# A change to a kernel

A Trainium2 kernel in raw Bass. Each change is traced through the code before it is run; then its result is given, and at the end why.

## The inputs

From the reference program:

~~~python
kernel_name = 'mk_gnn_resnorm_d4_gnn_r16_9bc49c'
~~~

The reference program's inputs, by name, type and shape:

~~~text
x: float32 [3125, 128]
src: int32 [50000]
dst: int32 [50000]
edge_attr_128: float32 [50000, 128]
edge_weight: float32 [50000]
L0_gnn_W1: float32 [128, 128]
L0_gnn_b1: float32 [128]
L0_gnn_W2: float32 [128, 128]
L0_gnn_b2: float32 [128]
L0_gnn_W3: float32 [128, 128]
L0_gnn_b3: float32 [128]
L1_gnn_weight_l: float32 [128, 128]
L1_gnn_weight_r: float32 [128, 128]
L1_gnn_att: float32 [1, 4, 32]
L1_gnn_bias: float32 [128]
L2_gnn_W_f: float32 [384, 128]
L2_gnn_b_f: float32 [128]
L2_gnn_W_s: float32 [384, 128]
L2_gnn_b_s: float32 [128]
L3_gnn_conv_W: float32 [10, 128, 128]
L3_gnn_conv_b: float32 [10, 128]
L3_gnn_ln_g: float32 [10, 128]
L3_gnn_ln_b: float32 [10, 128]
L3_gnn_res_W: float32 [128, 128]
L3_gnn_res_b: float32 [128]
L3_gnn_res_g: float32 [128]
L3_gnn_res_beta: float32 [128]
~~~

## The kernel

This version passes the check below. Parts that the changes do not touch are left out, as marked.

~~~python
import numpy as np
import concourse.bass as bass
from concourse import mybir
F32 = mybir.dt.float32
I32 = mybir.dt.int32
BF16 = mybir.dt.bfloat16
F32R = mybir.dt.float32r
ALU = mybir.AluOpType
ACT = mybir.ActivationFunctionType
AX = mybir.AxisListType
N = 3125
E = 50000
D = 128
# ... lines 14 to 58 left out
def constants(nc, c):
    s_c = c["sems"].take("constants_step")
    with nc.Block() as block:
        @block.gpsimd
# ... lines 63 to 92 left out
def edge_lanes(nc, c, d, x_src, x_dst, x_w, x, columns):
    from contextlib import ExitStack
    with ExitStack() as ctx:
        def sb(name, shape, dt=F32):
            return ctx.enter_context(nc.sbuf_tensor(name, shape, dt))
        def pb(name, shape, dt=F32):
            return ctx.enter_context(nc.psum_tensor(name, shape, dt))
# ... lines 100 to 134 left out
        earlier = c["dinv_b"][:, 2560:2688]
# ... lines 136 to 155 left out
        block = ctx.enter_context(nc.Block())
        @block.sync
# ... lines 158 to 165 left out
        @block.scalar
# ... lines 167 to 178 left out
        @block.gpsimd
# ... lines 180 to 218 left out
        @block.tensor
# ... lines 220 to 251 left out
        @block.vector
        def _(dve):
# ... lines 254 to 266 left out
            o.link(vec.tensor_tensor(node[:, 0, :, :], node[:, 1, :, :], own[:, 0, :].unsqueeze(2).to_broadcast([128, GC, G]), ALU.add))
# ... lines 268 to 314 left out
def build_adjacency(nc, c, d, stage, ly):
    from contextlib import ExitStack
    with ExitStack() as ctx:
        def sb(name, shape, dt=F32):
            return ctx.enter_context(nc.sbuf_tensor(name, shape, dt))
# ... lines 320 to 336 left out
        acc = ctx.enter_context(nc.psum_tensor("adjacency_sum", [128, BANKS, 512], F32))
        xacc = ctx.enter_context(nc.psum_tensor("extra_adjacency_sum", [128, 512], F32))
        xps = ctx.enter_context(nc.psum_tensor("extra_psum", [128, 512], F32))
# ... lines 340 to 351 left out
        block = ctx.enter_context(nc.Block())
# ... lines 353 to 356 left out
        @block.gpsimd
# ... lines 358 to 376 left out
        @block.vector
        def _(dve):
# ... lines 379 to 392 left out
            for n, (b, j, u) in enumerate(units):
# ... lines 394 to 396 left out
                if n not in byact:
                    vec.tensor_tensor(ohr[:, k, 0:m, 0:T], c["ramp"][:, 0:T].unsqueeze(1).to_broadcast([128, m, T]),
                                      tab[:, 0, g0:g0 + m].unsqueeze(2).to_broadcast([128, m, T]), ALU.is_equal)
# ... lines 400 to 428 left out
        @block.tensor
# ... lines 430 to 469 left out
        @block.scalar
# ... lines 471 to 511 left out
        @block.sync
# ... lines 513 to 526 left out
def shared_tensors(nc):
    def sb(name, shape, dt=F32):
        return nc.alloc_sbuf_tensor(name, shape, dt)
    return {
# ... lines 531 to 536 left out
        "att_by_head": sb("att_by_head", [128, HEADS]),
# ... lines 538 to 545 left out
HEADS, HF = 4, 32
SLOPE = 0.2
LOG_EXP = "natural_log_exp_and_others"
def scope(nc, stack):
    def sb(name, shape, dt=F32):
        return stack.enter_context(nc.sbuf_tensor(name, shape, dt))
    def pb(name, shape, dt=F32):
        return stack.enter_context(nc.psum_tensor(name, shape, dt))
# ... lines 554 to 558 left out
PQ = 4
# ... lines 560 to 565 left out
class EdgePath:
# ... lines 567 to 576 left out
        self.after = sb("pairs_up_to_tile", [NS - 1, 1])
# ... lines 578 to 595 left out
    def loads(self, act):
        cut, mid = 128 * 128 * (UTL - 1), 128 * (E // 128)
        act.wait_ge(self.s_pad, 1)
        for row, x, sem in ((self.dst_i, self.x_dst, self.s_ld), (self.src_i, self.x_src, self.s_ls)):
            act.dma_start(row[:, 0:UTL - 1, :], x[0:cut].rearrange("(t p e) -> p t e", p=128, e=128)).then_inc(sem, 16)
            act.dma_start(row[0:FULL, UTL - 1, :], x[cut:mid].rearrange("(p e) -> p e", e=128)).then_inc(sem, 16)
            act.dma_start(row[FULL:FULL + 1, UTL - 1, 0:LAST], x[mid:E].unsqueeze(0)).then_inc(sem, 16)
# ... lines 603 to 611 left out
    def pool(self, pool):
# ... lines 613 to 629 left out
        o.link(g.affine_select(out=by_head[:, :], in_=by_head[:, :], compare_op=ALU.is_ge, fill=0.0, base=0,
                               pattern=[[-HF, HEADS]], channel_multiplier=1))
        o.link(g.affine_select(out=by_head[:, :], in_=by_head[:, :], compare_op=ALU.is_ge, fill=0.0, base=HF - 1,
                               pattern=[[HF, HEADS]], channel_multiplier=-1))
# ... lines 634 to 736 left out
class Layers:
    def __init__(self, nc, c, ctx, tag, weights, vectors, norm, ring=None):
# ... lines 739 to 751 left out
    def take_weights(self):
        self.s_w = self.c["sems"].take(self.tag + "_weights_loaded")
# ... lines 754 to 763 left out
    def load_layer(self, eng, l):
        eng.dma_start(self.w[:, l, :], self.weights[l]).then_inc(self.s_w, 16)
        for r, v in enumerate(self.vectors):
            eng.dma_start(self.rows[r * self.L + l:r * self.L + l + 1, :], v[l].unsqueeze(0)).then_inc(self.s_w, 16)
# ... lines 768 to 862 left out
class NodesNorm:
    def __init__(self, nc, c, ctx, other, out):
# ... lines 865 to 870 left out
        self.spread = sb("out_square_sum", [T, 2, WIDE])
# ... lines 872 to 889 left out
    def scalar(self, act, j):
# ... lines 891 to 898 left out
        self.nc.scalar.activation(self.scale[:, j % 2, 0:k], self.spread[:, j % 2, 0:k], ACT.Ln, bias=self.eps[0:T, 0:1], scale=1.0 / D).then_inc(self.s_ln, 1)
# ... lines 900 to 904 left out
    def vector(self, dve, j):
# ... lines 906 to 912 left out
        vec.scalar_tensor_tensor(rows, self.total[:, j % 2, 0:k].unsqueeze(2).to_broadcast([T, k, D]), -1.0 / D, turned, ALU.mult, ALU.add).then_inc(self.s_c, 1)
# ... lines 914 to 916 left out
        vec.tensor_reduce(self.spread[:, j % 2, 0:k], self.sq[:, 0:k, :], AX.X, ALU.add).then_inc(self.s_v, 1)
        dve.wait_ge(self.s_dv, j + 1)
        vec.tensor_tensor(rows, rows, self.scale[:, j % 2, 0:k].unsqueeze(2).to_broadcast([T, k, D]), ALU.mult).then_inc(self.s_o, 1)
# ... lines 920 to 926 left out
class TablesTail:
    def __init__(self, nc, c, d, ctx, norm, weights, rows, room, path):
# ... lines 929 to 934 left out
        self.s_w, self.s_m, self.s_p, self.s_r, self.s_c = (c["sems"].take("gat_" + n) for n in (
# ... lines 936 to 939 left out
    def load(self, eng):
        for k, w in enumerate(self.weights):
            eng.dma_start(self.w[:, k * D:(k + 1) * D], w).then_inc(self.s_w, 16)
    def tensor(self, pe, j):
        if j == 0:
            pe.wait_ge(self.s_w, 32)
# ... lines 946 to 1040 left out
def gcn_layers(nc, c, d, ly, tail, path=None, branch=None, nodes=None, tables=None, head=None):
# ... lines 1042 to 1044 left out
    with ExitStack() as ctx:
# ... lines 1046 to 1078 left out
        block = ctx.enter_context(nc.Block())
        @block.sync
        def _(sp):
            if tables is not None:
                sp.wait_ge(c["dinv_stored"], 16)
                sp.dma_start(c["dinv_b"][:, :], d["dinv"].unsqueeze(0).to_broadcast([128, N])).then_inc(c["dinv_loaded"], 16)
# ... lines 1085 to 1098 left out
        @block.gpsimd
# ... lines 1100 to 1104 left out
        @block.tensor
        def _(pe):
            if head is None:
                pe.wait_ge(ly.s_w, ly.loads)
# ... lines 1109 to 1190 left out
        @block.scalar
# ... lines 1192 to 1234 left out
        @block.vector
        def _(dve):
# ... lines 1237 to 1240 left out
            if head is None:
                dve.wait_ge(ly.s_w, ly.loads)
# ... lines 1243 to 1245 left out
            if norm:
# ... lines 1247 to 1250 left out
                vec.tensor_tensor(w[:, :, :], w[:, :, :], wm[:, 1, :].unsqueeze(2).to_broadcast([128, L, D]), ALU.subtract).then_inc(s_cs, 1)
# ... lines 1252 to 1256 left out
            def scale(l, b):
# ... lines 1258 to 1260 left out
                vec.tensor_tensor(h[l % 2][:, s0:s0 + k, :], hp[0:T, m % 2, 0:k, :],
                                  c["dinv_n"][:, s0:s0 + k].unsqueeze(2).to_broadcast([T, k, D]), ALU.mult).then_inc(s_hs, 1)
# ... lines 1263 to 1292 left out
                if branch is not None:
                    branch.vector(dve, n)
                if nodes is not None and n > ended:
                    nodes.vector(dve, n - ended - 1)
                if norm:
                    dve.wait_ge(s_dv, n + 1)
                    if n >= 1:
                        dve.wait_ge(s_out, n)
                    vec.scalar_tensor_tensor(yb[:, 0:cols], yk, vecs[:, l:l + 1], sq[:, 0:cols], ALU.add, ALU.mult).then_inc(s_nm, 1)
                if n >= ended:
                    if n == ended and branch is not None:
                        dve.wait_ge(branch.s_x, NSP)
                    dve.wait_ge(s_out, n + 1)
                    if tables is not None:
                        tail.vector(dve, n - ended)
                        tables.vector(dve, n - ended)
                    if nodes is not None:
                        nodes.vector_sum(dve, n - ended)
            if nodes is not None:
                nodes.vector(dve, NSP - 1)
def four(nc, eng, table, b, top):
    return nc.values_load_multi_w_load_instructions(
        table[0:1, b * PQ:(b + 1) * PQ], engines=(eng.engine,), min_val=0, max_val=top,
        skip_runtime_bounds_check_because="a pair's tile is a count of NS - 1 comparisons, its unit the pair's place less that count")[1]
SB = 16
NSB = KP // SB
PER_SB = SB // PQ
BEHIND = PER_SB + 6
BRIDGE_AT = 30
HOLD = BEHIND + 6
def attention(nc, c, d, att, rows, acc, meanwhile):
    from contextlib import ExitStack
    with ExitStack() as ctx:
        sb, pb = scope(nc, ctx)
        HW = HF + 1
        SW = HEADS * HW
        L = PQ * 128
        NL = HEADS * SB
        att_c = sb("att_column", [128, 1])
        att_bd = c["att_by_head"]
        first = sb("superblock_first_node", [T, NSB])
        others = sb("superblock_other_nodes", [T, NSB])
        breaks = sb("lane_breaks", [NL, 3, 4, 128], BF16)
        passes = sb("lane_passes", [1, NSB, 2, HEADS, SB + 1], BF16)
        xj = sb("source_rows", [128, HOLD, PQ, D])
        dr = sb("att_node_rows", [T, 4, L], BF16)
        oht = sb("att_node_onehot_t", [T, 2, L], BF16)
        far = sb("node_distance", [128, PQ, T])
        oh = sb("att_node_onehot", [128, 4, PQ, T])
        low = sb("score_terms_sloped", [128, 2, L])
        u = sb("score_terms", [128, 3, L])
        sc_e = sb("scores", [128, NL])
        up = sb("max_so_far", [NL, 128])
        lane_top = sb("lane_segment_max", [NL, 128])
        ends = sb("lane_end_max", [1, 2, HEADS, SB + 1])
        NE = HEADS * (SB + 1)
        run = sb("max_along_lanes", [1, 2, 2 * NE + 4])
        beside = sb("max_beside_lane_row", [1, 2, NL])
        side = sb("max_beside_lane", [NL, 2])
        half = sb("segment_max_left", [NL, 128])
        top = sb("segment_max", [NL, 128])
        df = sb("score_less_max", [NL, 128])
        wt = sb("weights_by_lane", [NL, 128])
        fall = sb("max_change", [1, HEADS])
        drop = sb("max_change_guarded", [1, HEADS])
        keep = sb("carried_share", [1, HEADS])
        scale = sb("carried_scale", [T, HEADS])
        msg = sb("messages", [128, 2, PQ, HEADS, HW])
        p_z = pb("score_terms_psum", [128, 2, 512])
        p_s = pb("score_psum", [128, 2, 512])
        p_x = pb("lane_psum", [128, 512])
        p_w = pb("weight_psum", [128, 512])
        p_a = pb("pair_sum_psum", [128, 2, 512])
        p_T, p_r, p_c, p_k = p_x[0:NL, 0:128], p_x[0:1, 128:128 + 2 * NL], p_x[0:NL, 384:386], p_x[0:T, 388:388 + HEADS]
        names = ("inputs_loaded", "passes_ready", "att_ready", "first_spread", "first_ready", "sums_cleared", "onehot_t", "distance", "onehot",
                 "terms_sum", "terms_sloped", "terms", "scores", "scores_copied", "scores_turned", "max_so_far", "lane_max", "ends_turned", "ends_copied", "ends_run", "beside",
                 "change", "change_guarded", "side_turned", "side_copied", "left_max", "max", "less_max", "share", "share_spread", "scale",
                 "weights_by_lane", "weights", "weights_copied", "messages", "pair_sums", "rescaled", "node_sums", "halves_added")
        (s_in, s_ps, s_at, s_fs, s_fr, s_cl, s_oht, s_far, s_oh, s_z, s_lo, s_u, s_s, s_sc, s_T, s_up, s_lt, s_r, s_rc, s_rn, s_bd,
         s_fl, s_dp, s_c, s_cc, s_hf, s_tp, s_d, s_k, s_kk, s_sl, s_x, s_w, s_wc, s_msg, s_A, s_rs, s_O, s_hv) = (c["sems"].take("att_" + n) for n in names)
# ... lines 1373 to 1379 stand in the diff
        LATE, AHEAD = NPB + 2 - BEHIND, 2
        def sums(b):
            return p_z if b >= LATE and (b - LATE) % 2 == 0 else p_a
        @block.gpsimd
        def _(pool):
            for b in range(NPB):
                if b >= HOLD:
                    pool.wait_ge(s_msg, b - HOLD + 1)
                for q in range(PQ):
                    pool.indirect_dma_start(xj[:, b % HOLD, q, :], None, d["h_r"],
                                            bass.IndirectOffsetOnAxis(ap=c["pair_src"][:, b * PQ + q:b * PQ + q + 1], axis=0)).then_inc(s_g[b % HOLD], 16)
            for b in range(NPB - HOLD, NPB):
                pool.wait_ge(s_g[b % HOLD], 16 * PQ * (b // HOLD + 1))
            for s0, n in GROUPS:
                pool.wait_ge(s_O, min(NU + s0 + n, KP))
                nc.gpsimd.tensor_tensor(acc[:, 0, s0:s0 + n, :], acc[:, 0, s0:s0 + n, :], acc[:, 1, s0:s0 + n, :], ALU.add).then_inc(s_hv, 1)
            pool.wait_ge(s_hv, len(GROUPS))
        @block.sync
        def _(sp):
            with nc.allow_non_contiguous_dma(reason="one value to a partition"):
                sp.dma_start(att_c[:, :], att.rearrange("o h f -> (h f) o")).then_inc(s_in, 16)
            for b in range(NPB):
                k, s = b % 4, b // PER_SB
                if b == BRIDGE_AT:
                    meanwhile(sp)
                if b % PER_SB == 0:
                    if s >= 3:
                        sp.wait_ge(s_d, s - 2)
                    for h in range(HEADS):
                        sp.dma_start(breaks[h * SB:(h + 1) * SB, s % 3, :, :], d["breaks"][:, s * SB:(s + 1) * SB, :].rearrange("w j e -> j w e")
                                     ).then_inc(s_bk[s % 3], 16)
                if b >= 4:
                    sp.wait_ge(s_oht, b - 3)
                sp.dma_start(dr[:, k, :], d["pair_dst"][b * PQ:(b + 1) * PQ, :].rearrange("k e -> (k e)").unsqueeze(0).to_broadcast([T, L])
                             ).then_inc(s_dr[k], 16)
            for b in range(NPB - 4, NPB):
                sp.wait_ge(s_dr[b % 4], 16 * (b // 4 + 1))
            for s in range(NSB - 3, NSB):
                sp.wait_ge(s_bk[s % 3], 16 * HEADS * (s // 3 + 1))
        @block.tensor
        def _(pe):
            def terms(b):
                tile = four(nc, pe, c["pair_tile"], b, NS - 1)
                pe.wait_ge(s_oht, b + 1)
                pe.wait_ge(s_g[b % HOLD], 16 * PQ * (b // HOLD + 1))
                if b >= 2:
                    pe.wait_ge(s_u, b - 1)
                for q in range(PQ):
                    o = p_z[:, b % 2, q * 128:(q + 1) * 128]
                    nc.tensor.matmul(o, xj[:, b % HOLD, q, :], c["ident"][:, :], start=True, stop=False, is_transpose=True)
                    for p in range(PARTS):
                        m = nc.tensor.matmul(o, rows[:, p, bass.ds(tile[q], 1), :].rearrange("r o f -> r (o f)"), oht[:, b % 2, q * 128:(q + 1) * 128],
                                             start=False, stop=p == PARTS - 1)
                m.then_inc(s_z, 1)
            def scores(b):
                s = b // PER_SB
                pe.wait_ge(s_u, b + 1)
                if s >= 2:
                    pe.wait_ge(s_sc, s - 1)
                for q in range(PQ):
                    j = b % PER_SB * PQ + q
                    m = nc.tensor.matmul(p_s[:, s % 2, j:NL:SB], u[:, b % 3, q * 128:(q + 1) * 128], att_bd[:, :], start=True, stop=True)
                m.then_inc(s_s, 1)
            def turn_scores(s):
                pe.wait_ge(s_sc, s + 1)
                if s >= 1:
                    pe.wait_ge(s_sl, s)
                nc.tensor.transpose(p_T, sc_e[:, :], c["ident"][:, :]).then_inc(s_T, 1)
            def turn_ends(s):
                pe.wait_ge(s_lt, s + 1)
                nc.tensor.matmul(p_r[:, 0:NL], lane_top[:, 127:128], c["ident"][0:NL, 0:NL], start=True, stop=True)
                nc.tensor.matmul(p_r[:, NL:2 * NL], lane_top[:, 0:1], c["ident"][0:NL, 0:NL], start=True, stop=True).then_inc(s_r, 1)
            def turn_sides(s):
                pe.wait_ge(s_bd, s + 1)
                nc.tensor.matmul(p_c[:, 0:1], beside[0:1, 0, :], c["ones"][0:1, 0:1], start=True, stop=True)
                nc.tensor.matmul(p_c[:, 1:2], beside[0:1, 1, :], c["ones"][0:1, 0:1], start=True, stop=True
                                 ).then_inc(s_c, 1)
            def weights(s):
                pe.wait_ge(s_d, s + 1)
                pe.wait_ge(s_k, s + 1)
                nc.tensor.matmul(p_k, c["ones"][0:1, 0:T], keep[:, :], start=True, stop=True).then_inc(s_kk, 1)
# ... lines 1461 to 1466 stand in the diff
                pe.wait_ge(s_oh, b + 1)
                if b >= LATE:
                    pe.wait_ge(s_O, PQ * (b - 1))
                elif b >= 1:
                    pe.wait_ge(s_O, PQ * b)
                for q in range(PQ):
                    m = nc.tensor.matmul(sums(b)[0:T, q // 2, (q % 2) * SW:(q % 2 + 1) * SW], oh[:, b % 4, q, :],
                                         msg[:, b % 2, q, :, :].rearrange("p h f -> p (h f)"), start=True, stop=True)
                m.then_inc(s_A, 1)
            nc.tensor.matmul(p_x[0:T, 0:NSB], c["ones"][0:1, 0:T], c["pair_dst"][0:1, 0:KP:SB], start=True, stop=True).then_inc(s_fs, 1)
            pe.wait_ge(s_at, 1)
            pe.wait_ge(s_fr, 2)
            for i in range(NPB + BEHIND + 1):
                if at(i, 2) is not None:
                    turn_ends(at(i, 2))
                if at(i, 3) is not None:
                    turn_sides(at(i, 3))
                if 2 <= i <= NPB + 1:
                    scores(i - 2)
                if at(i, 4) is not None:
                    weights(at(i, 4))
                if at(i, 1) is not None:
                    turn_scores(at(i, 1))
                if i > BEHIND:
                    scatter(i - BEHIND - 1)
                if i < NPB:
                    terms(i)
        @block.scalar
        def _(act):
# ... lines 1496 to 1501 stand in the diff
                nc.scalar.copy(msg[:, b % 2, :, :, HF:HW].rearrange("p q h o -> p q (h o)"), p_w[:, 0:NL].rearrange("p (h j) -> p j h", h=HEADS)[:, r:r + PQ, :]
                               ).then_inc(s_wc, 1)
            def onehots(b):
                if b >= 1:
                    act.wait_ge(s_oh, b)
                for q in range(PQ):
                    k = b * PQ + q
                    i = nc.scalar.activation(far[:, q, :], c["ramp"][:, 0:T], ACT.Abs, bias=c["pair_dst"][:, k:k + 1], scale=-1.0)
                i.then_inc(s_far, 1)
                act.wait_ge(s_far, b + 1)
                if b >= 4:
                    act.wait_ge(s_A, b - 3)
                nc.scalar.activation(oh[:, b % 4, :, :], far[:, :, :], ACT.Relu, bias=1.0, scale=-1.0).then_inc(s_oh, 1)
            def sloped(b):
                act.wait_ge(s_z, b + 1)
                if b >= 2:
                    act.wait_ge(s_u, b - 1)
                nc.scalar.activation(low[:, b % 2, :], p_z[:, b % 2, :], ACT.Copy, scale=SLOPE).then_inc(s_lo, 1)
            def copy_scores(s):
                act.wait_ge(s_s, PER_SB * (s + 1))
                if s >= 1:
                    act.wait_ge(s_T, s)
                nc.scalar.copy(sc_e[:, :], p_s[:, s % 2, 0:NL]).then_inc(s_sc, 1)
            def copy_ends(s):
                act.wait_ge(s_r, s + 1)
                if s >= 1:
                    act.wait_ge(s_dp, s)
                    nc.scalar.copy(ends[:, 0, :, 0:1], run[:, (s - 1) % 2, 0:NE].rearrange("o (h j) -> o h j", h=HEADS)[:, :, SB:SB + 1])
                nc.scalar.copy(ends[:, 0, :, 1:SB + 1], p_r[:, 0:NL].rearrange("o (h j) -> o h j", h=HEADS))
                nc.scalar.copy(ends[:, 1, :, 0:SB], p_r[:, NL:2 * NL].rearrange("o (h j) -> o h j", h=HEADS)).then_inc(s_rc, 1)
            def share(s):
                act.wait_ge(s_dp, s + 1)
                if s >= 1:
                    act.wait_ge(s_kk, s)
                nc.scalar.activation(keep[:, :], drop[:, :], ACT.Exp).then_inc(s_k, 1)
            def exponents(s):
                act.wait_ge(s_d, s + 1)
                if s >= 1:
                    act.wait_ge(s_w, s)
                nc.scalar.activation(wt[:, :], df[:, :], ACT.Exp).then_inc(s_x, 1)
            nc.scalar.activation(acc[:, :, :, :].rearrange("r w s f -> r (w s f)"), c["ramp"][0:T, 0:1].to_broadcast([T, 2 * NS * SW]), ACT.Copy, scale=0.0
                                 ).then_inc(s_cl, 1)
            act.wait_ge(s_ps, 1)
            for i in range(NPB + BEHIND):
                if at(i, 4) is not None:
                    exponents(at(i, 4))
                if at(i, 1) is not None:
                    copy_scores(at(i, 1))
                if i >= BEHIND:
                    copy_weights(i - BEHIND)
                if 1 <= i <= NPB:
                    sloped(i - 1)
                if at(i, 2) is not None:
                    copy_ends(at(i, 2))
                if at(i, 3) is not None:
                    share(at(i, 3))
                if 0 <= i - BEHIND + AHEAD < NPB:
                    onehots(i - BEHIND + AHEAD)
            nc.scalar.activation(c["h_t"][:, :], c["ramp"][:, 0:1].to_broadcast([128, N]), ACT.Copy, scale=0.0)
        @block.vector
        def _(dve):
            vec = nc.vector
            vec.memset(passes[:, :, 0, :, 0:1], NEG)
            vec.memset(passes[:, :, 1, :, SB:SB + 1], NEG)
            vec.memset(ends[:, :, :, :], NEG)
            for w, o in ((0, 1), (1, 0)):
                i = vec.tensor_copy(passes[:, :, w, :, o:o + SB], c["lane_passes"][0:1, w, :].rearrange("o (s j) -> o s j", j=SB).unsqueeze(2).to_broadcast([1, NSB, HEADS, SB]))
            i.then_inc(s_ps, 1)
            dve.wait_ge(s_ps, 1)
            dve.wait_ge(s_fs, 1)
            vec.tensor_scalar(first[:, :], p_x[0:T, 0:NSB], c["lane"][0:T, 0:1], None, ALU.is_equal).then_inc(s_fr, 1)
            vec.tensor_scalar(others[:, :], p_x[0:T, 0:NSB], c["lane"][0:T, 0:1], None, ALU.not_equal).then_inc(s_fr, 1)
            dve.wait_ge(s_in, 16)
            vec.tensor_scalar(att_bd[:, :], att_bd[:, :], att_c[:, 0:1], None, ALU.mult).then_inc(s_at, 1)
            dve.wait_ge(s_fr, 2)
            def onehots_t(b):
                dve.wait_ge(s_dr[b % 4], 16 * (b // 4 + 1))
                if b >= 2:
                    dve.wait_ge(s_z, b - 1)
                vec.tensor_scalar(oht[:, b % 2, :], dr[:, b % 4, :], c["lane"][0:T, 0:1], None, ALU.is_equal).then_inc(s_oht, 1)
            def leaky(b):
                dve.wait_ge(s_lo, b + 1)
                if b >= 3:
                    dve.wait_ge(s_s, b - 2)
                vec.tensor_tensor(u[:, b % 3, :], low[:, b % 2, :], p_z[:, b % 2, :], ALU.max).then_inc(s_u, 1)
            def lane_maxima(s):
                dve.wait_ge(s_T, s + 1)
                dve.wait_ge(s_bk[s % 3], 16 * HEADS * (s // 3 + 1))
                if s >= 1:
                    dve.wait_ge(s_d, s)
                vec.tensor_tensor_scan(up[:, :], breaks[:, s % 3, 0, :], p_T, NEG, ALU.add, ALU.max).then_inc(s_up, 1)
                dve.wait_ge(s_up, s + 1)
                vec.tensor_tensor_scan(lane_top[:, ::-1], breaks[:, s % 3, 1, ::-1], up[:, ::-1], NEG, ALU.add, ALU.max).then_inc(s_lt, 1)
            def along_lanes(s):
                k = s % 2
                dve.wait_ge(s_rc, s + 1)
                forth, back = run[:, k, 0:NE], run[:, k, NE + 1:2 * NE + 1]
                def flat(x):
                    return x.rearrange("o h j -> o (h j)")
                vec.tensor_tensor_scan(forth, flat(passes[:, s, 0, :, :]), flat(ends[:, 0, :, :]), NEG, ALU.add, ALU.max).then_inc(s_rn, 1)
                vec.tensor_tensor_scan(back[:, ::-1], flat(passes[:, s, 1, :, :])[:, ::-1], flat(ends[:, 1, :, :])[:, ::-1], NEG, ALU.add, ALU.max
                                       ).then_inc(s_rn, 1)
                dve.wait_ge(s_rn, 2 * (s + 1))
                if s >= 1:
                    dve.wait_ge(s_c, s)
                vec.tensor_copy(beside[:, :, :].rearrange("o w (h j) -> o w h j", h=HEADS),
                                run[:, k, :].rearrange("o (w x) -> o w x", w=2)[:, :, 0:NE].rearrange("o w (h j) -> o w h j", h=HEADS)[:, :, :, 0:SB]).then_inc(s_bd, 1)
                if s >= 1:
                    dve.wait_ge(s_k, s)
                vec.tensor_tensor(fall[:, :], ends[:, 0, :, 0], back.rearrange("o (h j) -> o h j", h=HEADS)[:, :, 0], ALU.subtract).then_inc(s_fl, 1)
                dve.wait_ge(s_fl, s + 1)
                vec.tensor_scalar(drop[:, :], fall[:, :], 0.0, None, ALU.min).then_inc(s_dp, 1)
            def maxima(s):
                dve.wait_ge(s_c, s + 1)
                vec.tensor_copy(side[:, :], p_c).then_inc(s_cc, 1)
                dve.wait_ge(s_cc, s + 1)
                vec.scalar_tensor_tensor(half[:, :], breaks[:, s % 3, 2, :], side[:, 0:1], lane_top[:, :], ALU.add, ALU.max).then_inc(s_hf, 1)
                dve.wait_ge(s_hf, s + 1)
                vec.scalar_tensor_tensor(top[:, :], breaks[:, s % 3, 3, :], side[:, 1:2], half[:, :], ALU.add, ALU.max).then_inc(s_tp, 1)
                dve.wait_ge(s_tp, s + 1)
                if s >= 1:
                    dve.wait_ge(s_x, s)
                vec.tensor_tensor(df[:, :], p_T, top[:, :], ALU.subtract).then_inc(s_d, 1)
            def carried(s):
                dve.wait_ge(s_kk, s + 1)
                if s >= 2:
                    dve.wait_ge(s_rs, 2 * (s - 1))
# ... lines 1629 to 1636 stand in the diff
                dve.wait_ge(s_A, b + 1)
                carries = b % PER_SB == 0 and b
                if carries:
                    dve.wait_ge(s_sl, s + 1)
                    dve.wait_ge(s_O, PQ * b)
                    for w in range(2):
                        heads = acc[:, w, bass.ds(tile[0], 1), :].rearrange("r o (h f) -> r (o h) f", h=HEADS)
                        vec.tensor_tensor(heads, heads, scale[:, :].unsqueeze(2).to_broadcast([T, HEADS, HW]), ALU.mult).then_inc(s_rs, 1)
                for q in range(PQ):
                    k = b * PQ + q
                    dve.wait_ge(s_O, k - 1) if k >= 2 else dve.wait_ge(s_cl, 1)
                    if carries and q < 2:
                        dve.wait_ge(s_rs, 2 * s)
                    o = acc[:, q % 2, bass.ds(tile[q], 1), :].rearrange("r o f -> r (o f)")
                    vec.tensor_tensor(o, o, sums(b)[0:T, q // 2, (q % 2) * SW:(q % 2 + 1) * SW], ALU.add).then_inc(s_O, 1)
            onehots_t(0)
            for i in range(NPB + BEHIND + 1):
                if BEHIND <= i < NPB + BEHIND:
                    message(i - BEHIND)
                if 1 <= i <= NPB:
                    leaky(i - 1)
                if at(i, 2) is not None:
                    along_lanes(at(i, 2))
                if at(i, 3) is not None:
                    maxima(at(i, 3))
                if i + 1 < NPB:
                    onehots_t(i + 1)
                if at(i, 4) is not None:
                    carried(at(i, 4))
                if at(i, 1) is not None:
                    lane_maxima(at(i, 1))
                if i > BEHIND:
                    merge(i - BEHIND - 1)
class Bridge:
    def __init__(self, nc, c, ctx):
        sb, _ = scope(nc, ctx)
        self.w = sb("gate_node_weights", [128, 2, 2 * D])
        self.bias = sb("gate_bias", [T, 2 * D])
        self.att_bias = sb("attention_bias", [128, 1])
        self.s_w, self.s_n = (c["sems"].take("bridge_" + n) for n in ("weights_loaded", "weights_negated"))
    def load(self, eng, nc, w_f, w_s, b_f, b_s, att_bias):
        for t in range(2):
            eng.dma_start(self.w[:, t, 0:D], w_f[t * D:(t + 1) * D, :]).then_inc(self.s_w, 16)
            eng.dma_start(self.w[:, t, D:2 * D], w_s[t * D:(t + 1) * D, :]).then_inc(self.s_w, 16)
        eng.dma_start(self.bias[:, 0:D], b_f.unsqueeze(0).to_broadcast([T, D])).then_inc(self.s_w, 16)
        eng.dma_start(self.bias[:, D:2 * D], b_s.unsqueeze(0).to_broadcast([T, D])).then_inc(self.s_w, 16)
        with nc.allow_non_contiguous_dma(reason="one value to a partition"):
            eng.dma_start(self.att_bias[:, :], att_bias.unsqueeze(1)).then_inc(self.s_w, 16)
    LOADS = 16 * 7
GROUPS = [(s, min(4, NS - s)) for s in range(0, NS, 4)]
def bridge_and_gate(nc, c, d, br, acc, rows, ea, w_f, w_s, ly, room):
    from contextlib import ExitStack
    with ExitStack() as ctx:
        sb, pb = scope(nc, ctx)
        HW, W, NG_ = HF + 1, 2 * D, len(GROUPS)
        near, wide = room
        out = near[0:T, 0:2 * 4 * W].rearrange("r (k s f) -> r k s f", k=2, s=4)
        y = near[0:T, 8 * W:8 * W + 8 * D].rearrange("r (k s f) -> r k s f", k=2, s=4)
        t = near[:, 8 * W + 8 * D:8 * W + 8 * D + 2 * CW].rearrange("f (k c) -> f k c", k=2)
        we = sb("edge_weights", [128, W])
        xj = near[:, 0:4 * PQ * W].rearrange("p (k q f) -> p k q f", k=4, q=PQ)
        e_n = sb("edge_features", [128, 4, PQ, D])
        e_t = sb("edge_features_t", [128, 2, PQ * 128])
        dr = sb("gate_node_rows", [T, 4, PQ * 128], BF16)
        oh = sb("gate_node_onehot", [128, 4, PQ, T])
        oht = sb("gate_node_onehot_t", [T, 2, PQ * 128], BF16)
        z = wide[:, N:N + 2 * PQ * W].rearrange("p (k q f) -> p k q f", k=2, q=PQ)
        ab = sb("gate_core_abs", [128, PQ, W])
        sp_ = sb("gate_core_softplus", [128, PQ, W])
        msg = sb("gate_messages", [128, 2, PQ, D])
        odd = wide[:, 0:N]
        den = sb("weight_sum", [T, 2, 4, HEADS])
        inv = sb("weight_sum_inverse", [T, 2, 4, HEADS])
        sq = sb("norm1_squares", [128, 2, CW])
        eps = sb("norm1_eps", [128, 1])
        full = sb("gate_target_full", [T, 3, 4, W])
        banks = pb("gate_banks", [128, 8, 512])
        CORES = 3
        p_t = banks[:, 0, :].rearrange("f (k r) -> f k r", k=4)
        p_v = banks[:, 1, :]
# ... lines 1717 to 1734 left out
        (s_w, s_wn, s_cl, s_oh, s_oht, s_eT, s_et, s_z, s_zr, s_ab, s_ex, s_ln, s_sp, s_gt, s_msg, s_A, s_O, s_fin) = (
# ... lines 1736 to 1739 left out
        block = ctx.enter_context(nc.Block())
# ... lines 1741 to 1746 left out
        @block.gpsimd
# ... lines 1748 to 1760 left out
        @block.sync
        def _(sp):
            def edges(b):
# ... lines 1764 to 1766 left out
                sp.dma_start(dr[:, k, :], d["pair_dst"][b * PQ:(b + 1) * PQ, :].rearrange("k e -> (k e)").unsqueeze(0).to_broadcast([T, PQ * 128])
# ... lines 1768 to 1773 left out
            sp.dma_start(we[:, 0:D], w_f[2 * D:3 * D, :]).then_inc(s_w, 16)
            sp.dma_start(we[:, D:W], w_s[2 * D:3 * D, :]).then_inc(s_w, 16)
# ... lines 1776 to 1783 left out
            sp.wait_ge(ly.s_w, ly.loads)
# ... lines 1785 to 1787 left out
        @block.tensor
        def _(pe):
# ... lines 1790 to 1834 left out
            def core(b):
# ... lines 1836 to 1842 left out
                if b >= CORES:
                    pe.wait_ge(s_msg, b - CORES + 1)
# ... lines 1845 to 1851 left out
            def scatter(b):
                pe.wait_ge(s_msg, b + 1)
                if b >= 1:
                    pe.wait_ge(s_O, PQ * b)
                for q in range(PQ):
                    m = nc.tensor.matmul(p_a[:, q * T:(q + 1) * T], msg[:, b % 2, q, :], oh[:, b % 4, q, :], start=True, stop=True)
                m.then_inc(s_A, 1)
# ... lines 1859 to 1884 left out
        @block.scalar
# ... lines 1886 to 1944 left out
        @block.vector
        def _(dve):
            vec = nc.vector
            vec.memset(eps[:, :], EPS).then_inc(s_e, 1)
            def normed(g):
                s0, n = GROUPS[g]
                a = acc[:, 0, s0:s0 + n, :].rearrange("r s (h f) -> r s h f", h=HEADS)
                vec.tensor_scalar(den[:, g % 2, 0:n, :], a[:, :, :, HF:HW].rearrange("r s h o -> r s (h o)"), 1e-16, None, ALU.max).then_inc(s_sg, 1)
# ... lines 1953 to 1957 left out
                vec.tensor_tensor(y[:, g % 2, 0:n, :].rearrange("r s (h f) -> r (s h) f", h=HEADS), a[:, :, :, 0:HF].rearrange("r s h f -> r (s h) f"),
                                  inv[:, g % 2, 0:n, :].rearrange("r s h -> r (s h)").unsqueeze(2).to_broadcast([T, n * HEADS, HF]), ALU.mult).then_inc(s_y, 1)
# ... lines 1960 to 1970 left out
            def biased(g):
# ... lines 1972 to 1975 left out
                vec.tensor_tensor(stage[g % 4][:, 0:n, :], p_src[g % 2][:, 0:n, :], br.bias[:, :].unsqueeze(1).to_broadcast([T, n, W]), ALU.add).then_inc(s_sc, 1)
# ... lines 1977 to 1986 left out
            def onehots(b):
# ... lines 1988 to 1991 left out
                if b >= 4:
                    dve.wait_ge(s_A, b - 3)
                vec.tensor_tensor(oh[:, b % 4, :, :], c["ramp"][:, 0:T].unsqueeze(1).to_broadcast([128, PQ, T]),
                                  c["pair_dst"][:, b * PQ:(b + 1) * PQ].unsqueeze(2).to_broadcast([128, PQ, T]), ALU.is_equal).then_inc(s_oh, 1)
# ... lines 1996 to 2001 left out
            def softplus(b):
                dve.wait_ge(s_ln, b + 1)
                if b >= 1:
                    dve.wait_ge(s_msg, b)
                vec.scalar_tensor_tensor(sp_[:, :, :], z[:, b % 2, :, :], 0.0, core_of(b), ALU.max, ALU.add).then_inc(s_sp, 1)
            def message(b):
                dve.wait_ge(s_gt, b + 1)
                dve.wait_ge(s_oh, b + 1)
                if b >= 2:
                    dve.wait_ge(s_A, b - 1)
                vec.tensor_tensor(msg[:, b % 2, :, :], gate_of(b), sp_[:, :, D:W], ALU.mult).then_inc(s_msg, 1)
            def merge(b):
                node = four(nc, dve, c["pair_node"], b, N - T)
                dve.wait_ge(s_A, b + 1)
# ... lines 2016 to 2028 left out
            for i in range(NG_ + 3):
# ... lines 2030 to 2033 left out
                if i == 0:
                    dve.wait_ge(br.s_w, br.LOADS)
# ... lines 2036 to 2043 left out
                if i == 3:
                    dve.wait_ge(s_w, 32)
# ... lines 2046 to 2068 left out
def graph_network(nc, a, out):
# ... lines 2070 to 2081 left out
    near = middle.enter_context(nc.sbuf_tensor("near_room", [128, PARTS * NS * D // 2], F32))
# ... lines 2083 to 2106 left out
    with middle:
        sb, _ = scope(nc, middle)
        wide = sb("wide_room", [128, 2 * NS * HEADS * (HF + 1)])
# ... lines 2110 to 2143 left out
~~~

## The check

Each version is built for the chip and then run in the instruction-level simulator with its race detector on. The run must end, and the outputs must be finite and agree with the reference within bounds. A version can fail by a data race, a semaphore race, a deadlock, NaN or inf, wrong values, a read of memory that it has not written, or a refusal by the build. The simulator fills memory that was never written with NaN and refuses most reads of bytes that still belong to an earlier tile. The race detector takes semaphore waits and drains, with what follows from them, as order. Queue order serves between TensorE's matmuls and transposes, except in the row-tile case below; on another engine it does not order a compute instruction's write after an earlier compute instruction's read, whatever the distance. It also counts as data races, when nothing orders them, two engines on one PSUM bank and 32-partition quadrant, reads included; two matmuls from different row tiles of one tiling mode into one bank and quadrant; and two Pool instructions in which different Q7 cores both read or both write the same 16 partitions, the cores being counted from each operand's start partition. A wait on an engine's compute instruction covers its earlier compute instructions. Most reads of SBUF or PSUM bytes last written under another tensor's name are refused, padding included.

## Change 1, to the kernel above

~~~diff
--- before.py
+++ after.py
@@ -1373,7 +1373,7 @@
         s_g = [c["sems"].take(f"att_sources_gathered_{k}") for k in range(HOLD)]
         s_dr = [c["sems"].take(f"att_node_rows_loaded_{k}") for k in range(4)]
         s_bk = [c["sems"].take(f"att_breaks_loaded_{k}") for k in range(3)]
-        block = ctx.enter_context(nc.Block())
+        block = ctx.enter_context(nc.Block(no_gpsimd_drain=True))
         def at(i, t):
             s, r = divmod(i - PER_SB - 1 - t, PER_SB)
             return s if r == 0 and 0 <= s < NSB else None
@@ -1461,6 +1461,7 @@
                 pe.wait_ge(s_x, s + 1)
                 if s >= 1:
                     pe.wait_ge(s_wc, PER_SB * s)
+                    pe.wait_ge(s_msg, PER_SB * s)
                 nc.tensor.transpose(p_w[:, 0:NL], wt[:, :], c["ident"][0:NL, 0:NL]).then_inc(s_w, 1)
             def scatter(b):
                 pe.wait_ge(s_msg, b + 1)
@@ -1496,6 +1497,8 @@
             nc.scalar.preload_act_table_set(LOG_EXP)
             def copy_weights(b):
                 act.wait_ge(s_w, b // PER_SB + 1)
+                if b >= 1:
+                    act.wait_ge(s_msg, b)
                 if b >= 2:
                     act.wait_ge(s_A, b - 1)
                 r = b % PER_SB * PQ
@@ -1629,8 +1632,10 @@
                 vec.scalar_tensor_tensor(scale[:, :], p_k, first[:, s:s + 1], others[:, s:s + 1].to_broadcast([T, HEADS]), ALU.mult, ALU.add).then_inc(s_sl, 1)
             def message(b):
                 dve.wait_ge(s_wc, b + 1)
+                r = b % PER_SB * PQ
+                spread = p_w[:, 0:NL].rearrange("p (h j) -> p j h", h=HEADS)[:, r:r + PQ, :]
                 vec.tensor_tensor(msg[:, b % 2, :, :, 0:HF], xj[:, b % HOLD, :, :].rearrange("p q (h f) -> p q h f", h=HEADS),
-                                  msg[:, b % 2, :, :, HF:HW].to_broadcast([128, PQ, HEADS, HF]), ALU.mult).then_inc(s_msg, 1)
+                                  spread.unsqueeze(3).to_broadcast([128, PQ, HEADS, HF]), ALU.mult).then_inc(s_msg, 1)
             def merge(b):
                 tile = four(nc, dve, c["pair_tile"], b, NS - 1)
                 s = b // PER_SB
~~~

### Trace

1. Hunks in order, no judgement.
   - The attention block is opened with `no_gpsimd_drain=True`; this touches the Pool queue's end of block.
   - PE `weights(s)` gains `pe.wait_ge(s_msg, PER_SB * s)` before the transpose into `p_w`.
   - ACT `copy_weights(b)` gains `act.wait_ge(s_msg, b)` for b >= 1.
   - DVE `message(b)` takes its second input from `p_w` (PSUM, `weight_psum`) instead of column HF of `msg` (SBUF).

2. Does Pool work remain open at the block's end? The gathers post on `s_g[b % HOLD]`, HOLD = 10 + 6 = 16. The Pool waits, for the last 16 values of b, for `16 * PQ * (b // HOLD + 1)`, the full count of each slot, so every gather has landed. Its adds into `acc` increment `s_hv`, and `pool.wait_ge(s_hv, len(GROUPS))` covers them all. Nothing needs the drain. The builder's handling of the keyword is not printed; the verdict does not rest on it.

3. Is the new operand legal? `xj` is in SBUF and `spread` in PSUM. The Trainium skill's PSUM page allows a VectorE instruction one tensor input from PSUM, and a read of fp32 there is allowed. The output `msg` is SBUF.

4. Shapes. `p_w[:, 0:64]` as `p (h j) -> p j h` gives [128, 16, 4], steps 1 and 16. With r = 0, 4, 8, 12 the slice is [128, 4, 4]; `unsqueeze(3)` and the broadcast give [128, 4, 4, 32]. `xj` and the output have the same shape. Three free dims. The index order (q, h) equals that of the ACT copy, and `msg` and `p_w` are both F32, so the factor is the same value.

5. PSUM tenancy: p_z 2, p_s 2, p_x 1, p_w 1, p_a 2, a total of 8 banks. `p_w` fills its own bank. Its users are the PE transpose, the ACT copy and now the DVE message; `sums(b)` chooses only p_z or p_a.

6. Is ACT against DVE ordered on that bank? message(0) waits `s_wc` >= 1, so copy 0 is done. copy 1 waits `s_msg` >= 1, so message 0 is done. Middle, b = 21: the message waits wc >= 22, and copy 22 waits msg >= 22, which is message 21. Last, b = NPB-1: the same pair. They strictly alternate.

7. PE against DVE: the s = 0 transpose has no earlier message. For s = 1 the transpose waits msg >= 4, so messages 0..3 are finished; message 4 follows copy 4, which waits `s_w` >= 2. General s has the same form, so neither overlap nor early overwrite exists.

8. Can the new waits close a cycle? PER_SB = 4, BEHIND = 10. `at(i, 4)` is s at i = 9 + 4s. Take s = 1, i = 13. PE `weights(1)` needs message 3, the first call of DVE trip 13. That needs copy 3, in ACT trip 13, which needs `s_w` >= 1 (PE trip 9), `s_msg` >= 3 (DVE trip 12) and `s_A` >= 2 (scatter 1, PE trip 12). Before copy 3, ACT runs exponents(1): `s_d` >= 2 comes from maxima at DVE trip 12, and `s_w` >= 1. No link returns to PE trip 13.

9. DVE must also finish trip 12 before message 3. leaky(11) uses terms(11) from PE trip 11 and sloped from ACT trip 12. merge(1) uses scatter(1), PE trip 12. onehots_t(13) needs `s_z` >= 12, terms(11). maxima(1) uses turn_sides, PE trip 12. All precede PE trip 13.

10. ACT copy b, trip b+10, needs message b-1 from DVE trip b+9. In such a trip DVE may wait for carried (`s_kk`, PE same trip) or lane_maxima (`s_T`, PE same trip via ACT copy_scores same trip). Those belong to trip b+9, before ACT's trip b+10. At i = 9+4s, PE waits for message in the same trip, which comes ahead of carried on DVE, so `s_kk` is not needed by it. No cycle.

11. Do `msg` slots stay ordered? message(b) still waits `s_wc` b+1, whose ACT copy waited `s_A` b-1, so scatter(b-2) has read the slot. scatter(b) waits msg b+1, which carries copy b as well. The `xj` reuse still hangs on `s_msg`.

12. `s_msg` is raised by DVE alone, one per message in order, and thresholds are exact counts; extra waiters add no ambiguity.

13. Weighing: no fault found. The riskiest access is DVE's read of `p_w` against the next ACT copy and transpose; `act.wait_ge(s_msg, b)` and `pe.wait_ge(s_msg, PER_SB * s)` close it. The forecast is a pass.

Verdict before the run: it passes the check (chance of passing: 92 in 100).

### Result

The version passed the check. It also gave the right result on a Trainium2 chip.

## Why change 1 passed

A near version failed with a data race:

~~~text
PsumBankConflict: PSUM bank conflict (core 0): Activation READ(weight_psum) and the earlier DVE READ(weight_psum) both use PSUM bank 5, partitions 0-31, and nothing orders them: the earlier instruction is DVE instruction #879 and engine Activation is only synchronized with DVE instructions through #874.
Prior Instruction I-21716 : DVE TensorTensor wait:S[att_weights]>=1 out=[dt.float32@messages_set:[[1056, 128], [33, 16], [1, 32]]] in=[dt.float32@source_rows_set:[[8192, 128], [1, 512]], dt.float32@weight_psum_set:[[512, 128], [1, 4], [16, 4], [0, 32]]] op=AluOpType.mult  update:S[att_messages]++1
[cut]
~~~

From that version to this one:

~~~diff
--- before.py
+++ after.py
@@ -1466,5 +1466,4 @@
             def scatter(b):
                 pe.wait_ge(s_msg, b + 1)
-                pe.wait_ge(s_wc, b + 1)
                 pe.wait_ge(s_oh, b + 1)
                 if b >= LATE:
@@ -1499,4 +1498,6 @@
             def copy_weights(b):
                 act.wait_ge(s_w, b // PER_SB + 1)
+                if b >= 1:
+                    act.wait_ge(s_msg, b)
                 if b >= 2:
                     act.wait_ge(s_A, b - 1)
@@ -1631,7 +1632,5 @@
                 vec.scalar_tensor_tensor(scale[:, :], p_k, first[:, s:s + 1], others[:, s:s + 1].to_broadcast([T, HEADS]), ALU.mult, ALU.add).then_inc(s_sl, 1)
             def message(b):
-                dve.wait_ge(s_w, b // PER_SB + 1)
-                if b >= 2:
-                    dve.wait_ge(s_A, b - 1)
+                dve.wait_ge(s_wc, b + 1)
                 r = b % PER_SB * PQ
                 spread = p_w[:, 0:NL].rearrange("p (h j) -> p j h", h=HEADS)[:, r:r + PQ, :]
~~~

The easiest place to break is bank 5, `weight_psum`. Before the change only the PE transpose and the ACT copy used it; now the DVE `message` reads it as well. Two orders are needed between the readers. `dve.wait_ge(s_wc, b + 1)` puts message b after copy b, and `act.wait_ge(s_msg, b)` puts copy b after message b-1, so the two strictly alternate. `pe.wait_ge(s_msg, PER_SB * s)` keeps the next transpose behind the last message of the previous superblock.

The near version started `message` on `s_w`, as the DVE instruction's `wait:S[att_weights]>=1` shows, and its `copy_weights` had no wait on `s_msg`. Both engines could therefore read the bank once the transpose was done. The checker names an Activation read against DVE instruction #879, with Activation synchronized only through #874. The message does not print the ACT instruction; a `copy_weights` copy is the likely one.

The deciding rule is in the message and the check. The Trainium skill's PSUM page agrees: reads by ScalarE and VectorE on one bank and 32-partition quadrant collide on silicon. The near version was not run on a chip as far as is shown; this version gave the right result there.

The trace in hindsight. The forecast was right. Step 6 decided it: message b waits for copy b and copy b+1 waits for message b, which is exactly the order the near version lacked. Step 7 did the same for the PE transpose, and steps 8 to 10 traced the new waits for a cycle; the recounted trips (13 for `weights(1)` and message 3, 12 for scatter 1 and `maxima(1)`) agree. Step 2 left the builder's handling of `no_gpsimd_drain=True` open; the pass settles that the keyword is accepted here.

To carry over. When a second engine starts reading a PSUM bank that another engine already reads, check order in both directions, read against read included: this reader after the other's read, and the other's next read after this one.
